# Startup store and load ordering, the split of the ELU work into halves with a new schedule, and the turning of the row maxima on the tensor engine

A Trainium2 kernel in raw Bass, reviewed for correctness before it was run.

## The reference

~~~python
import numpy as np
import jax
import jax.numpy as jnp
def _softmax(x, axis=-1):
    return jax.nn.softmax(x, axis=axis)
def _gelu(x):
    return jax.nn.gelu(x, approximate=True)
def _silu(x):
    return jax.nn.silu(x)
def _sigmoid(x):
    return jax.nn.sigmoid(x)
def _layernorm(x, axis=-1, eps=1e-05):
    m = jnp.mean(x, axis=axis, keepdims=True)
    v = jnp.var(x, axis=axis, keepdims=True)
    return (x - m) / jnp.sqrt(v + eps)
def _scatter_add(tgt, idx, src, axis=0):
    return tgt.at[idx].add(src)
def _segment_sum(src, seg, n):
    return jax.ops.segment_sum(src, seg, n)
kernel_name = 'mk_prb_d1_jaxref_r8_94a32c'
def setup_inputs(seed: int=0):
    np.random.seed(seed)
    _w = jnp.asarray
    def _L0_attn_setup():
        import jax, jax.numpy as jnp
        import numpy as np
        D_MODEL, N_QUERY, N_HEAD = (128, 2, 8)
        D_HEAD = D_MODEL // (N_QUERY * N_HEAD)
        KV = D_HEAD * N_HEAD
        def _reference_tuple_inner(x, Wq, Wk, Wv, memory, memory_norm, memory_weight):
            B, S, _ = x.shape
            QH = N_QUERY * N_HEAD
            scale = 1.0 / jnp.sqrt(jnp.float32(D_HEAD))
            q = x @ Wq
            k = x @ Wk
            v = x @ Wv
            q4 = q.reshape(B, S, QH, D_HEAD)
            k4 = jnp.repeat(k.reshape(B, S, N_HEAD, D_HEAD), N_QUERY, axis=2)
            v4 = jnp.repeat(v.reshape(B, S, N_HEAD, D_HEAD), N_QUERY, axis=2)
            scores = jnp.einsum('bsnd,btnd->bnst', q4, k4) * scale
            probs = jax.nn.softmax(scores, axis=-1)
            a_dot = jnp.einsum('bnst,btnd->bsnd', probs, v4)
            sigma_q = jax.nn.elu(q.reshape(B, S, N_QUERY, KV))
            num = sigma_q @ memory
            den = (sigma_q @ memory_norm)[..., None]
            a_mem = (num / den).reshape(B, S, QH, D_HEAD)
            sigma_k = jax.nn.elu(k)
            retrieved = sigma_k @ memory / (sigma_k @ memory_norm)[..., None]
            new_memory = memory + jnp.einsum('bsk,bsv->kv', sigma_k, v - retrieved)
            new_memory_norm = memory_norm + jnp.sum(sigma_k, axis=(0, 1))
            w = jax.nn.sigmoid(memory_weight)
            out = (a_dot * (1.0 - w) + a_mem * w).reshape(B, S, D_MODEL)
            return (out, new_memory, new_memory_norm)
        key = jax.random.key(seed)
        ks = jax.random.split(key, 6)
        B, S = (2, 256)
        x = jax.random.normal(ks[0], (B, S, D_MODEL), jnp.float32)
        Wq = jax.random.normal(ks[1], (D_MODEL, D_MODEL), jnp.float32) / np.sqrt(D_MODEL)
        Wk = jax.random.normal(ks[2], (D_MODEL, KV), jnp.float32) / np.sqrt(D_MODEL)
        Wv = jax.random.normal(ks[3], (D_MODEL, KV), jnp.float32) / np.sqrt(D_MODEL)
        memory = jax.random.normal(ks[4], (KV, KV), jnp.float32)
        memory_norm = jnp.ones((KV,), jnp.float32)
        memory_weight = jnp.ones((1,), jnp.float32)
        return {'x': x, 'Wq': Wq, 'Wk': Wk, 'Wv': Wv, 'memory': memory, 'memory_norm': memory_norm, 'memory_weight': memory_weight}
    _L0_attn_in = _L0_attn_setup()
    def _L0_ffn_setup():
        import jax, jax.numpy as jnp
        import numpy as np
        E, TOPK, R = (8, 2, 16)
        D, H, GH = (128, 16, 32)
        HD = D // H
        SCALE = HD ** (-0.5)
        def _svd_moe(x, Wm, U, S, V, b, idx, gates):
            main = jnp.einsum('bsd,od->bso', x, Wm)
            Ug, Sg, Vg = (U[idx], S[idx], V[idx])
            xv = jnp.einsum('bsd,bkrd->bksr', x, Vg)
            xvs = xv * Sg[:, :, None, :]
            eo = jnp.einsum('bksr,bkor->bkso', xvs, Ug)
            expert = jnp.einsum('bkso,bk->bso', eo, gates)
            return main + expert + b
        key = jax.random.key(seed)
        ks = jax.random.split(key, 32)
        B, S = (32, 257)
        inp = {'hidden_states': jax.random.normal(ks[0], (B, S, D), jnp.float32)}
        inp['gw1'] = jax.random.normal(ks[1], (GH, D), jnp.float32) * 0.02
        inp['gb1'] = jnp.zeros((GH,), jnp.float32)
        inp['gw2'] = jax.random.normal(ks[2], (E, GH), jnp.float32) * 0.02
        inp['gb2'] = jnp.zeros((E,), jnp.float32)
        i = 3
        for p in ('q', 'k', 'v', 'o'):
            inp[p + 'Wm'] = jax.random.normal(ks[i], (D, D), jnp.float32) * 0.02
            i += 1
            inp[p + 'U'] = jax.random.normal(ks[i], (E, D, R), jnp.float32) * 0.02
            i += 1
            inp[p + 'S'] = jax.random.normal(ks[i], (E, R), jnp.float32) * 0.1
            i += 1
            inp[p + 'V'] = jax.random.normal(ks[i], (E, R, D), jnp.float32) * 0.02
            i += 1
            inp[p + 'b'] = jnp.zeros((D,), jnp.float32)
        return inp
    _L0_ffn_in = _L0_ffn_setup()
    _d = {'L0_attn_x': _L0_attn_in['x'], 'L0_attn_Wq': _L0_attn_in['Wq'], 'L0_attn_Wk': _L0_attn_in['Wk'], 'L0_attn_Wv': _L0_attn_in['Wv'], 'L0_attn_memory': _L0_attn_in['memory'], 'L0_attn_memory_norm': _L0_attn_in['memory_norm'], 'L0_attn_memory_weight': _L0_attn_in['memory_weight'], 'L0_ffn_gw1': _L0_ffn_in['gw1'], 'L0_ffn_gb1': _L0_ffn_in['gb1'], 'L0_ffn_gw2': _L0_ffn_in['gw2'], 'L0_ffn_gb2': _L0_ffn_in['gb2'], 'L0_ffn_qWm': _L0_ffn_in['qWm'], 'L0_ffn_qU': _L0_ffn_in['qU'], 'L0_ffn_qS': _L0_ffn_in['qS'], 'L0_ffn_qV': _L0_ffn_in['qV'], 'L0_ffn_qb': _L0_ffn_in['qb'], 'L0_ffn_kWm': _L0_ffn_in['kWm'], 'L0_ffn_kU': _L0_ffn_in['kU'], 'L0_ffn_kS': _L0_ffn_in['kS'], 'L0_ffn_kV': _L0_ffn_in['kV'], 'L0_ffn_kb': _L0_ffn_in['kb'], 'L0_ffn_vWm': _L0_ffn_in['vWm'], 'L0_ffn_vU': _L0_ffn_in['vU'], 'L0_ffn_vS': _L0_ffn_in['vS'], 'L0_ffn_vV': _L0_ffn_in['vV'], 'L0_ffn_vb': _L0_ffn_in['vb'], 'L0_ffn_oWm': _L0_ffn_in['oWm'], 'L0_ffn_oU': _L0_ffn_in['oU'], 'L0_ffn_oS': _L0_ffn_in['oS'], 'L0_ffn_oV': _L0_ffn_in['oV'], 'L0_ffn_ob': _L0_ffn_in['ob']}
    _x0 = _d['L0_attn_x']
    _d['L0_attn_x'] = jax.random.normal(jax.random.fold_in(jax.random.key(seed), 1), (4, 1024, 128), dtype=_x0.dtype)
    del _x0
    return _d
def reference(L0_attn_x, L0_attn_Wq, L0_attn_Wk, L0_attn_Wv, L0_attn_memory, L0_attn_memory_norm, L0_attn_memory_weight, L0_ffn_gw1, L0_ffn_gb1, L0_ffn_gw2, L0_ffn_gb2, L0_ffn_qWm, L0_ffn_qU, L0_ffn_qS, L0_ffn_qV, L0_ffn_qb, L0_ffn_kWm, L0_ffn_kU, L0_ffn_kS, L0_ffn_kV, L0_ffn_kb, L0_ffn_vWm, L0_ffn_vU, L0_ffn_vS, L0_ffn_vV, L0_ffn_vb, L0_ffn_oWm, L0_ffn_oU, L0_ffn_oS, L0_ffn_oV, L0_ffn_ob):
    def _L0_attn_ref(x, Wq, Wk, Wv, memory, memory_norm, memory_weight):
        import jax, jax.numpy as jnp
        import numpy as np
        D_MODEL, N_QUERY, N_HEAD = (128, 2, 8)
        D_HEAD = D_MODEL // (N_QUERY * N_HEAD)
        KV = D_HEAD * N_HEAD
        def _reference_tuple_inner(x, Wq, Wk, Wv, memory, memory_norm, memory_weight):
            B, S, _ = x.shape
            QH = N_QUERY * N_HEAD
            scale = 1.0 / jnp.sqrt(jnp.float32(D_HEAD))
            q = x @ Wq
            k = x @ Wk
            v = x @ Wv
            q4 = q.reshape(B, S, QH, D_HEAD)
            k4 = jnp.repeat(k.reshape(B, S, N_HEAD, D_HEAD), N_QUERY, axis=2)
            v4 = jnp.repeat(v.reshape(B, S, N_HEAD, D_HEAD), N_QUERY, axis=2)
            scores = jnp.einsum('bsnd,btnd->bnst', q4, k4) * scale
            probs = jax.nn.softmax(scores, axis=-1)
            a_dot = jnp.einsum('bnst,btnd->bsnd', probs, v4)
            sigma_q = jax.nn.elu(q.reshape(B, S, N_QUERY, KV))
            num = sigma_q @ memory
            den = (sigma_q @ memory_norm)[..., None]
            a_mem = (num / den).reshape(B, S, QH, D_HEAD)
            sigma_k = jax.nn.elu(k)
            retrieved = sigma_k @ memory / (sigma_k @ memory_norm)[..., None]
            new_memory = memory + jnp.einsum('bsk,bsv->kv', sigma_k, v - retrieved)
            new_memory_norm = memory_norm + jnp.sum(sigma_k, axis=(0, 1))
            w = jax.nn.sigmoid(memory_weight)
            out = (a_dot * (1.0 - w) + a_mem * w).reshape(B, S, D_MODEL)
            return (out, new_memory, new_memory_norm)
        return _reference_tuple_inner(x, Wq, Wk, Wv, memory, memory_norm, memory_weight)[0]
    def _L0_ffn_ref(hidden_states, gw1, gb1, gw2, gb2, qWm, qU, qS, qV, qb, kWm, kU, kS, kV, kb, vWm, vU, vS, vV, vb, oWm, oU, oS, oV, ob):
        import jax, jax.numpy as jnp
        import numpy as np
        E, TOPK, R = (8, 2, 16)
        D, H, GH = (128, 16, 32)
        HD = D // H
        SCALE = HD ** (-0.5)
        def _svd_moe(x, Wm, U, S, V, b, idx, gates):
            main = jnp.einsum('bsd,od->bso', x, Wm)
            Ug, Sg, Vg = (U[idx], S[idx], V[idx])
            xv = jnp.einsum('bsd,bkrd->bksr', x, Vg)
            xvs = xv * Sg[:, :, None, :]
            eo = jnp.einsum('bksr,bkor->bkso', xvs, Ug)
            expert = jnp.einsum('bkso,bk->bso', eo, gates)
            return main + expert + b
        B, S, _ = hidden_states.shape
        pooled = hidden_states.mean(axis=1)
        h = jax.nn.relu(pooled @ gw1.T + gb1)
        logits = h @ gw2.T + gb2
        top_vals, top_idx = jax.lax.top_k(logits, TOPK)
        gates = jax.nn.softmax(top_vals, axis=-1)
        q = _svd_moe(hidden_states, qWm, qU, qS, qV, qb, top_idx, gates) * SCALE
        k = _svd_moe(hidden_states, kWm, kU, kS, kV, kb, top_idx, gates)
        v = _svd_moe(hidden_states, vWm, vU, vS, vV, vb, top_idx, gates)
        def shp(t):
            return t.reshape(B, S, H, HD).transpose(0, 2, 1, 3)
        q, k, v = (shp(q), shp(k), shp(v))
        attn = jax.nn.softmax(jnp.einsum('bhsd,bhtd->bhst', q, k), axis=-1)
        ctx = jnp.einsum('bhst,bhtd->bhsd', attn, v)
        ctx = ctx.transpose(0, 2, 1, 3).reshape(B, S, D)
        out = _svd_moe(ctx, oWm, oU, oS, oV, ob, top_idx, gates)
        return out
    x = L0_attn_x
    xn = _layernorm(x, axis=-1)
    x = x + _L0_attn_ref(xn, L0_attn_Wq, L0_attn_Wk, L0_attn_Wv, L0_attn_memory, L0_attn_memory_norm, L0_attn_memory_weight) + _L0_ffn_ref(xn, L0_ffn_gw1, L0_ffn_gb1, L0_ffn_gw2, L0_ffn_gb2, L0_ffn_qWm, L0_ffn_qU, L0_ffn_qS, L0_ffn_qV, L0_ffn_qb, L0_ffn_kWm, L0_ffn_kU, L0_ffn_kS, L0_ffn_kV, L0_ffn_kb, L0_ffn_vWm, L0_ffn_vU, L0_ffn_vS, L0_ffn_vV, L0_ffn_vb, L0_ffn_oWm, L0_ffn_oU, L0_ffn_oS, L0_ffn_oV, L0_ffn_ob)
    return x
_drawn_inputs = setup_inputs
def setup_inputs(seed=0):
    import zlib
    import numpy as np
    out = dict(_drawn_inputs(seed))
    spreads = {'L0_attn_memory_norm': (1.0, 0.2),
     'L0_ffn_gb1': (0.0, 2.0),
     'L0_ffn_gb2': (0.0, 0.8),
     'L0_ffn_qb': (0.0, 2.0),
     'L0_ffn_kb': (0.0, 2.0),
     'L0_ffn_vb': (0.0, 2.0),
     'L0_ffn_ob': (0.0, 2.0)}
    factors = {'L0_attn_Wk': 64.0,
     'L0_attn_Wv': 64.0,
     'L0_ffn_gw1': 64.0,
     'L0_ffn_gw2': 64.0,
     'L0_ffn_qWm': 8.0,
     'L0_ffn_qU': 8.0,
     'L0_ffn_qS': 8.0,
     'L0_ffn_qV': 8.0,
     'L0_ffn_kWm': 8.0,
     'L0_ffn_kU': 8.0,
     'L0_ffn_kS': 8.0,
     'L0_ffn_kV': 8.0,
     'L0_ffn_vWm': 8.0,
     'L0_ffn_vU': 29.547,
     'L0_ffn_vS': 29.948,
     'L0_ffn_vV': 28.057,
     'L0_ffn_oWm': 8.0,
     'L0_ffn_oU': 23.422,
     'L0_ffn_oS': 22.661,
     'L0_ffn_oV': 25.323}
    for name, (base, spread) in spreads.items():
        noise = np.random.default_rng([zlib.crc32(name.encode()), seed]).standard_normal(out[name].shape)
        drawn = base * np.exp(spread * noise) if base else spread * noise
        out[name] = jnp.asarray(drawn.astype(out[name].dtype))
    for name, factor in factors.items():
        out[name] = (out[name] * factor).astype(out[name].dtype)
    return out
~~~

## The kernel before

This version passed the check below.

Parts that the change does not touch are left out, as marked.

~~~python
import concourse.bass as bass
from concourse import mybir
from contextlib import ExitStack
FP32 = mybir.dt.float32
BF16 = mybir.dt.bfloat16
ALU = mybir.AluOpType
ACT = mybir.ActivationFunctionType
AX = mybir.AxisListType
def attention_mix_kernel(nc, x, w_attn, w_main, u_t, v_er, s_er, b_qkv, b_o, g_w1, g_b1, g_w2, g_b2,
                         mem_aug, mem_w, ident_in, before_in, out):
    B, S, D = x.shape
    E = g_w2.shape[1]
    GH = g_w1.shape[1]
    HD = 8
    NH = D // HD
    T = S // 128
    J = 4
    HG = NH // J
    RG = 2 * HG
    RU = 2 * RG
    NG = B * RG
    NU = 2 * NG
    HQ = S // 2
    ST = HQ // 128
    GC = J * HD
    MW = D // 2 + 1
    SCALE = float(HD) ** -0.5
    EPS = 1e-5
    PARTS = 3
    TWO_ONES = 1.0 + 0x3F80 / 2 ** 23
    KR = 6 * HD
    Q_RUNS = [(0, 3, 0), (3, 2, 0), (5, 1, 0)]
    K_RUNS = [(0, 3, 0), (3, 2, 1), (5, 1, 2)]
    LOADS = 2 * (len(Q_RUNS) + len(K_RUNS))
    SHIFTS = 8
    JOB = 16 * PARTS
    q_parts = nc.dram_tensor("q_parts", (NG, J, PARTS, HD, S), BF16, kind="Internal").ap()
    k_parts = nc.dram_tensor("k_parts", (NG, J, PARTS, HD, S), BF16, kind="Internal").ap()
    ctx = ExitStack()
    with ctx:
        def sb(name, shape, dt=FP32):
            return ctx.enter_context(nc.sbuf_tensor(name, shape, dt))
        def sem(name):
            return ctx.enter_context(nc.semaphore(name))
# ... lines 45 to 107 left out
        psum = ctx.enter_context(nc.psum_tensor("psum", [128, 8 * 512], FP32))
# ... lines 109 to 135 left out
        memory_full = sem("memory_full")
        memory_inv = sem("memory_inv")
        memory_taken = sem("memory_taken")
        gate_step = sem("gate_step")
        gate_exp = sem("gate_exp")
        neg_ready = sem("neg_ready")
        tanh_ready = sem("tanh_ready")
        elu_step = sem("elu_step")
        elu_ready = sem("elu_ready")
        first_step = sem("first_step")
        first_split = sem("first_split")
        split_step = sem("split_step")
        first_stored = sem("first_stored")
        q_stored = sem("q_stored")
        k_stored = sem("k_stored")
        x_step = sem("x_step")
        max_loaded = [sem("max_loaded_even"), sem("max_loaded_odd")]
        exp_loaded = sem("exp_loaded")
        shift_loaded = sem("shift_loaded")
        v_staged = sem("v_staged")
        scores_ready = sem("scores_ready")
        exp_done = sem("exp_done")
        pv_done = sem("pv_done")
        pv_evac = sem("pv_evac")
        ring_full = sem("ring_full")
        ring_free = sem("ring_free")
        maxima_turned = sem("maxima_turned")
        maxima_taken = sem("maxima_taken")
        heads_turned = sem("heads_turned")
# ... lines 165 to 176 left out
        ACT_TAKES = 14
        GATE_STEPS = 12
        TAKE = {"x": 1, "q": 3, "k": 5, "v": 7}
        def take(name, part):
            return TAKE[name] + part % 2 + 6 * (part // 2)
        LEAD = T + T // 2 + 1
        FIRST, LAST = -LEAD, NU * T
        PERIOD = 4 * T
        ROW = RU * T
        LOOP_FROM = T
        ROUNDS = (LAST - LEAD - LOOP_FROM) // PERIOD
        LOOP_TO = LOOP_FROM + ROUNDS * PERIOD
        END = LAST + T // 2
        RR = ROW // PERIOD
        WORK = 2 * PERIOD
# ... lines 192 to 209 left out
        PER_ROUND = entries_before[LOOP_FROM + PERIOD] - entries_before[LOOP_FROM]
        def pv_bank(unit):
            return bank(6 + unit % 2)
        def slot(e):
            return bank(2 + 2 * (e % 2), 2)
        FREE = (LAST - LEAD + 1) * J
# ... lines 216 to 222 left out
        TENSOR = {5: ("x", 0), 6: ("x", 1), 7: ("hidden", 0), 12: ("logits", 0), 13: ("q", 0), 14: ("q", 1),
                  15: ("k", 0), 20: ("gates", 0), 21: ("k", 1), 22: ("v", 0), 23: ("v", 1), 29: ("memory", 0),
                  30: ("memory", 1), 31: ("memory", 2), 37: ("memory", 3), 38: ("weights", 0), 39: ("q", 2),
                  45: ("q", 3), 46: ("k", 2), 47: ("k", 3), 53: ("v", 2), 54: ("v", 3), 55: ("turn", 0),
                  61: ("turn", 1), 62: ("out", 0), 63: ("out", 1)}
        TENSOR_0 = {-13: ("hidden", 0), -12: ("logits", 0), -10: ("memory", 0), -9: ("memory", 1),
                    -8: ("memory", 2), -7: ("memory", 3), -5: ("gates", 0), -3: ("weights", 0), -2: ("q", 2),
                    -1: ("q", 3), 4: ("k", 2), 5: ("k", 3), 6: ("v", 2), 7: ("v", 3)}
        VECTOR = {0: [[("norm", 0)], []], 1: [[("norm", 1)], []], 4: [[("norm", 2)], [("norm", 3)]],
                  7: [[("hidden", 0)], []], 12: [[("gate", 1)], [("gate", 2)]], 13: [[("gate", 3)], [("gate", 4)]],
                  14: [[("gate", 5)], [("gate", 6)]], 15: [[("gate", 7)], [("gate", 8)]],
                  16: [[("gate", 9)], [("gate", 10)]], 17: [[("gate", 11)], [("gate", 12)]],
                  18: [[], [("gate", 13)]], 20: [[("gates", 0)], []], 21: [[("elu", 0)], []],
                  22: [[("elu", 1)], []], 23: [[("ug", 0), ("ug", 1)], [("ug", 2), ("ug", 3)]],
                  29: [[("memory", 0)], []], 30: [[("memory", 1)], []], 31: [[("memory", 2)], []],
                  37: [[("memory", 3)], []], 38: [[("weights", 0)], []], 48: [[("share", 0)], []],
                  49: [[("share", 1)], []], 51: [[("share", 2)], []], 52: [[("share", 3)], []],
                  62: [[("out", 0)], []], 63: [[("out", 1)], []]}
        VECTOR_0 = {-13: [[("hidden", 0)], []], -12: [[("gate", 1)], [("gate", 2)]],
                    -11: [[("gate", 3)], [("gate", 4)]], -10: [[("memory", 0), ("gate", 5)], [("gate", 6)]],
                    -9: [[("memory", 1), ("gate", 7)], [("gate", 8)]],
                    -8: [[("memory", 2), ("gate", 9)], [("gate", 10)]],
                    -7: [[("memory", 3), ("gate", 11)], [("gate", 12)]], -6: [[("gate", 13)], []],
                    -5: [[("gates", 0)], []], -4: [[("ug", 0), ("ug", 1), ("ug", 2), ("ug", 3)], []],
                    -3: [[("weights", 0)], []]}
        SCALAR = {13: [("gate exp", 0)], 16: [("neg", 0)], 18: [("tanh", 0)], 19: [("exp", 0)], 40: [("gather", 0)],
                  41: [("gather", 1)], 43: [("gather", 2)], 44: [("gather", 3)]}
        SCALAR_0 = {-11: [("gate exp", 0)]}
        OF_OUTPUT = ("turn", "out", "share", "gather")
        def first_row(b):
            return isinstance(b, int) and b == 0
        def wanted(work, b, o):
            return (o if work[0] in OF_OUTPUT else b) is not None
        def tensor_work(m, b, o):
            work = (TENSOR_0 if first_row(b) else TENSOR).get(m)
            return work if work and wanted(work, b, o) else None
        def stream(eng, substep, last):
            def rounds(count, index):
                with eng.Fori(0, count) as i:
                    for s in range(LOOP_FROM, LOOP_FROM + PERIOD):
                        substep(s, lambda base, step: index(i) * step + base, None, None, None)
            def work(b, o, at):
                for m in range(WORK):
                    substep(LOOP_FROM + m, at, m, b, o)
            for s in range(FIRST, LOOP_FROM):
                substep(s, fixed, s, 0, None)
            work(1, None, fixed)
            rounds(RR - 2, lambda i: i + 2)
            with eng.Fori(1, B - 1) as b:
                work(b + 1, b - 1, lambda base, step: b * (RR * step) + base)
                rounds(RR - 2, lambda i: b * RR + i + 2)
            done = (B - 1) * RR
            work(None, B - 2, lambda base, step: base + done * step)
            rounds(ROUNDS - done - 2, lambda i: i + (done + 2))
            for s in range(LOOP_TO, END):
                substep(s, fixed, None, None, None)
            last()
        def load_operand(eng, dst, slot_no, parts, group, runs, done):
            for h in range(2):
                rows = parts[group].rearrange("(p h) c d s -> h (c d) p s", h=2)[h]
                for block, count, part in runs:
                    at = 64 * h + HD * block
                    cols = slice(h, J, 2) if dst.shape[2] == J else slice(0, 2)
                    eng.dma_start(dst[at:at + HD * count, slot_no, cols, :],
                                  rows[HD * part:HD * (part + count)]).then_inc(done, 16)
        def store_parts(eng, k, b, done):
            for c, part in enumerate((part_hi[:, k, :], part_mid[:, k % 2, :], part_lo[:, k % 2, :])):
                dst, at = ((q_parts, c), (k_parts, PARTS - 1 - c))[k % 2]
                first = b * RG + (k // 2) * HG
                groups = slice(first, first + HG) if isinstance(b, int) else bass.ds(first, HG)
                eng.dma_start(dst[groups, :, at, :, :].rearrange("g j d s -> (g j) d s"), part).then_inc(done, 16)
        WEIGHTS = [(w_m[:, :, :], w_main), (u_sb[:, :, :], u_t), (v_sb[:, :, :], v_er), (s_sb[:, :], s_er),
                   (gw1[:, :], g_w1), (gb1[:, :], g_b1), (gw2[:, :], g_w2), (mem_sb[:, :], mem_aug),
                   (before[:, :, :], before_in), (ob_row[:, :], b_o.partition_broadcast(128)),
                   (gb2[:, :], g_b2), (mw[:, 0:1], mem_w.partition_broadcast(128)), (bias[:, :], b_qkv)]
        block = ctx.enter_context(nc.Block())
        @block.sync
        def _(sp):
            for b in range(B):
                sp.dma_start(x_all[:, b * T:(b + 1) * T, :],
                             x[b].rearrange("(t p) d -> p t d", p=128)).then_inc(x_rest if b else x_first, 16)
            for k in range(2):
                sp.wait_ge(first_split, k + 1)
                store_parts(sp, k, 0, first_stored)
            sp.wait_ge(first_stored, 2 * JOB)
            sp.wait_ge(init_done, 3)
            for g in range(2):
                load_operand(sp, max_q, g, q_parts, g, Q_RUNS, max_loaded[g])
                load_operand(sp, max_k, g, k_parts, g, K_RUNS, max_loaded[g])
                if g == 0:
                    sp.wait_ge(exp_init, 3)
                    load_operand(sp, exp_q, 0, q_parts, 0, Q_RUNS, exp_loaded)
                    load_operand(sp, exp_k, 0, k_parts, 0, K_RUNS, exp_loaded)
            def place_shift(unit, g, at):
                sp.wait_ge(maxima_taken, at(unit + 1, 8))
                half = unit % 2
                for c, src in enumerate((shift_hi, shift_lo)):
                    for h in range(2):
                        row = 64 * h + KR + c
                        for p in range(2):
                            first = (2 * h + p) * ST
                            sp.dma_start(exp_q[row:row + 1, g % 2, p, half * HQ:(half + 1) * HQ],
                                         src[first:first + ST, half, :]).then_inc(shift_loaded, 16)
            place_shift(0, 0, fixed)
            def group(g, at):
                if g + 1 < NG:
                    sp.wait_ge(scores_ready, at(8 * T * g + 1, 32 * T))
                    load_operand(sp, exp_q, (g + 1) % 2, q_parts, at(g + 1, 4), Q_RUNS, exp_loaded)
                    load_operand(sp, exp_k, (g + 1) % 2, k_parts, at(g + 1, 4), K_RUNS, exp_loaded)
                place_shift(2 * g + 1, g, at)
                if g + 2 < NG:
                    sp.wait_ge(ring_full, at(entry["max", 2 * T * (g + 1) - LEAD] + 1, 2 * PER_ROUND))
                    if (g + 2) % HG == 0:
                        sp.wait_ge(q_stored, at(JOB * ((g + 2) // HG), JOB))
                        sp.wait_ge(k_stored, at(JOB * ((g + 2) // HG), JOB))
                    load_operand(sp, max_q, g % 2, q_parts, at(g + 2, 4), Q_RUNS, max_loaded[g % 2])
                    load_operand(sp, max_k, g % 2, k_parts, at(g + 2, 4), K_RUNS, max_loaded[g % 2])
                if g + 1 < NG:
                    place_shift(2 * g + 2, g + 1, at)
            group(0, fixed)
            turns = (NG - 3) // HG
            with sp.Fori(0, turns) as i:
                for g in range(1, 1 + HG):
                    group(g, lambda base, step: i * step + base)
            for g in range(1 + turns * HG, NG):
                group(g, fixed)
            for h in range(2):
                sp.wait_ge(out_summed, 2 * (B - 1) + h + 1)
                sp.dma_start(out[B - 1, h * HQ:(h + 1) * HQ].rearrange("(t p) d -> p t d", p=128),
                             mixed[:, h * ST:(h + 1) * ST, :]).then_inc(last_stored, 16)
            sp.wait_ge(last_stored, 32)
            sp.wait_ge(out_stored, 16 * (B - 1))
        @block.gpsimd
        def _(pool):
            pool.memset(half_power[:, :], -0.5).then_inc(init_step, 1)
            pool.wait_ge(init_step, 1)
            def first_root(part, k):
                pool.wait_ge(pow_in, k + 1)
                pool.tensor_tensor(rstd[:, 0, part], rstd[:, 1, part], half_power[:, part],
                                   ALU.pow).then_inc(pow_out, 1)
            first_root(slice(0, T), 0)
            pool.memset(gate_h[:, :], 0.0).then_inc(init_done, 1)
            pool.memset(max_q[:, :, :, :].bitcast(FP32), 0.0).then_inc(init_done, 1)
            pool.memset(max_k[:, :, :, :].bitcast(FP32), 0.0).then_inc(init_done, 1)
            pool.memset(v_now[:, :, :, :, :], 0.0).then_inc(init_step, 1)
            pool.wait_ge(init_step, 2)
            pool.memset(v_now[:, :, :, :, HD:HD + 1], 1.0).then_inc(init_done, 1)
            pool.memset(exp_q[:, :, :, :].bitcast(FP32), 0.0).then_inc(exp_init, 1)
            pool.memset(exp_k[:, :, :, :].bitcast(FP32), 0.0).then_inc(init_step, 1)
            pool.wait_ge(init_step, 3)
            for h in range(2):
                pool.memset(exp_k[64 * h + 32:64 * h + 64, :, h:J:2, :].bitcast(FP32),
                            TWO_ONES).then_inc(exp_init, 1)
                pool.wait_ge(exp_init, 2 + h)
            first_root(slice(T, B * T), 1)
            def split(k, b):
                q_or_k = (q_stored, k_stored)[k % 2]
                pool.wait_ge(hi_ready, b * 4 + (k + 1))
                pool.tensor_tensor(rest[:, :], full[:, k, :], part_hi[:, k, :], ALU.subtract)
                if isinstance(b, int) and b == 0:
                    pool.wait_ge(first_stored, 2 * JOB)
                else:
                    pool.wait_ge(q_or_k, b * (2 * JOB) + (k // 2 - 1) * JOB)
                pool.tensor_tensor(part_mid[:, k % 2, :], full[:, k, :], part_hi[:, k, :],
                                   ALU.subtract).then_inc(split_step, 1)
                n = 2 * k - 3
                pool.wait_ge(split_step, b * 8 + n)
                pool.tensor_tensor(part_lo[:, k % 2, :], rest[:, :], part_mid[:, k % 2, :],
                                   ALU.subtract).then_inc(split_step, 1)
                pool.wait_ge(split_step, b * 8 + (n + 1))
                pool.tensor_tensor(pass_on[:, 0:1], half_power[0:1, 0:1], half_power[0:1, 0:1], ALU.add)
                store_parts(pool, k, b, q_or_k)
            def add_memory(b):
                am = a_mem.rearrange("p t a c -> p t (a c)")
# ... lines 397 to 430 left out
        def _(act):
            act.dma_start(ident[:, :], ident_in).then_inc(w_first, 16)
            act.dma_start(w_a[:, :, :], w_attn).then_inc(w_first, 16)
            for dst, src in WEIGHTS:
                act.dma_start(dst, src).then_inc(w_loaded, 16)
            act.wait_ge(w_loaded, 16 * len(WEIGHTS))
            nc.scalar.activation(mw[:, 1:2], mw[:, 0:1], ACT.Exp, scale=-1.0).then_inc(gate_exp, 1)
            def empty(name, part, b, src):
                n = take(name, part)
                half = slice((part % 2) * HQ, (part % 2 + 1) * HQ)
                branch = part // 2
                if n == 3 and not first_row(b):
                    act.wait_ge(q_stored, b * (2 * JOB) - JOB)
                    act.wait_ge(k_stored, b * (2 * JOB) - JOB)
                    act.wait_ge(elu_ready, b)
                act.wait_ge(to_act, b * ACT_TAKES + n)
                if name == "x":
                    nc.scalar.activation(xnt[:, half], src, ACT.Identity,
                                         accum_out=pooled[:, part:part + 1]).then_inc(act_took, 1)
                elif name == "v":
                    tiles = slice((part % 2) * ST, (part % 2 + 1) * ST)
                    heads = v_all[:, bass.ds((b % 2) * RG + branch * HG, HG), tiles, :, :].rearrange(
                        "p g t j d -> p t g (j d)")
                    nc.scalar.activation(heads, src.rearrange("p (t g c) -> p t g c", t=ST, g=HG),
                                         ACT.Identity).then_inc(act_took, 1)
                else:
                    k = 2 * branch + (name == "k")
                    off = bias[:, k % 2:k % 2 + 1] if branch else 0.0
                    nc.scalar.activation(full[:, k, half], src, ACT.Identity, bias=off).then_inc(act_took, 1)
            def round_hi(name, part, b):
                k = 2 * (part // 2) + (name == "k")
                half = slice((part % 2) * HQ, (part % 2 + 1) * HQ)
                act.wait_ge(act_took, b * ACT_TAKES + take(name, part))
                done = nc.scalar.activation(part_hi[:, k, half], full[:, k, half], ACT.Identity)
                if part % 2:
                    done.then_inc(hi_ready, 1)
            def prepare(name, part, b, o):
                if name == "gate exp":
                    act.wait_ge(gate_step, b * GATE_STEPS + 2)
                    nc.scalar.activation(gate_e[:, :], logits[:, :], ACT.Exp,
                                         bias=gate_s[:, 0:1]).then_inc(gate_exp, 1)
                elif name == "neg":
                    act.wait_ge(act_took, b * ACT_TAKES + take("q", 1))
                    nc.scalar.activation(elu_a[:, :], full[:, 0, :], ACT.Relu, scale=-1.0).then_inc(neg_ready, 1)
                elif name == "tanh":
                    act.wait_ge(neg_ready, b + 1)
                    nc.scalar.activation(elu_t[:, :], elu_a[:, :], ACT.Tanh, scale=-0.5)
                elif name == "exp":
                    if not first_row(b):
                        act.wait_ge(x_step, b * 2)
                    nc.scalar.activation(elu_e[:, :], elu_a[:, :], ACT.Exp, scale=-1.0).then_inc(tanh_ready, 1)
                elif name == "gather":
                    gather(part, o)
            def gather(hg, o):
                done = nc.scalar.activation(
                    ctx_b[:, :, hg * GC:(hg + 1) * GC].rearrange("p (h t) c -> p h t c", h=2),
                    ctx_all[:, bass.ds((o % 2) * RU + (RU // 2 + 2 * hg), 2), :, :], ACT.Identity)
                if hg == HG - 1:
                    done.then_inc(ctx_gathered, 1)
            def empty_turned(h, o, src):
                act.wait_ge(ct_ready, o * 2 + (h + 1))
                nc.scalar.activation(ctx_t[:, h * HQ:(h + 1) * HQ], src, ACT.Identity,
                                     bias=bias[:, 2:3]).then_inc(ct_evac, 1)
            def stage_v(g, at):
                nc.scalar.activation(v_now[:, g % 2, :, :, 0:HD], v_all[:, at(g, 2) % (2 * RG), :, :, :],
                                     ACT.Identity).then_inc(v_staged, 1)
            def last():
                o = B - 1
                act.wait_ge(elu_ready, B)
                for hg in range(HG):
                    act.wait_ge(heads_taken, o * RU + RU // 2 + 2 * hg + 2)
                    gather(hg, o)
                for h in range(2):
                    empty_turned(h, o, bank(2 + h))
            def substep(s, at, m, b, o):
                unit = s // T - 1
                work = tensor_work(m, b, o)
                for j in range(J):
                    if has_scores(s):
                        if j == 0 and s >= 2:
                            act.wait_ge(pv_done, at(s - 1, PERIOD))
                        n = J * s + j
                        act.wait_ge(scores_ready, at(n + 1, J * PERIOD))
                        nc.scalar.activation(p_exp[:, s % 2, j, :], bank(score_bank[n]), ACT.Exp,
                                             scale=SCALE).then_inc(exp_done, 1)
                    if j == 1:
                        if s % (2 * T) == 2 and 0 <= s < LAST - 2 * T:
                            stage_v(s // (2 * T) + 1, at)
                        if work and work[0] in TAKE:
                            empty(*work, b, pv_bank(s // T + 1))
                        if work and work[0] == "turn":
                            empty_turned(work[1], o, pv_bank(s // T + 1))
                    if j == 3:
                        if work and work[0] in ("q", "k"):
                            round_hi(*work, b)
                        for name, part in (SCALAR_0 if first_row(b) else SCALAR).get(m, []):
                            if wanted((name, part), b, o):
                                prepare(name, part, b, o)
                if s % T == 0 and 0 <= unit < NU:
                    act.wait_ge(pv_done, at(s, PERIOD))
                    nc.scalar.activation(pv_sb[:, unit % 2, :], bank(6 + unit % 2),
                                         ACT.Identity).then_inc(pv_evac, 1)
            for n, name in enumerate(("x", "q", "k")):
                for h in range(2):
                    empty(name, h, 0, bank(2 + 2 * n + h))
                    if n:
                        round_hi(name, h, 0)
            for name in ("neg", "tanh", "exp"):
                prepare(name, 0, 0, None)
            for h in range(2):
                empty("v", h, 0, bank(h))
            act.wait_ge(act_took, 8)
            act.wait_ge(init_done, 4)
            stage_v(0, fixed)
            stream(act, substep, last)
        @block.tensor
        def _(pe):
            def taken(name, part, b, o):
                if name in TAKE:
                    pe.wait_ge(act_took, b * ACT_TAKES + take(name, part))
                elif name == "hidden":
                    pe.wait_ge(hidden_ready, b + 1)
                elif name == "logits":
                    pe.wait_ge(gate_step, b * GATE_STEPS + 1)
                elif name == "gates":
                    pe.wait_ge(scale_taken, b + 1)
                elif name == "memory":
# ... lines 558 to 562 left out
                elif name == "out":
                    pe.wait_ge(out_summed, o * 2 + (part + 1))
            def prepare(name, part, b, o, dst):
                h, branch = part % 2, part // 2
                if name == "x":
# ... lines 568 to 571 left out
                elif name in ("q", "k"):
# ... lines 573 to 575 left out
                    w = (w_now if branch else w_a)[:, int(name == "k"), :]
                    nc.tensor.matmul(dst, w, xnt[:, h * HQ:(h + 1) * HQ], start=True, stop=True).then_inc(to_act, 1)
                elif name == "v":
                    w = (w_now if branch else w_a)[:, 2, :]
# ... lines 580 to 592 left out
                elif name == "logits":
                    pe.wait_ge(hidden_ready, b + 1)
                    nc.tensor.matmul(dst[0:2 * GH, 128:128 + E], gate_h[:, :], gw2[:, :],
                                     start=True, stop=True).then_inc(logits_full, 1)
                elif name == "gates":
                    pe.wait_ge(gates_ready, b + 1)
                    nc.tensor.matmul(dst[:, 192:193], gate_rep[:, :, :].rearrange("b e r -> b (e r)"),
                                     ident[0:1, 0:1], start=True, stop=True).then_inc(gates_full, 1)
                elif name == "memory":
                    if first_row(b):
# ... lines 603 to 636 left out
            def substep(s, at, m, b, o):
                unit, kt = s // T, s % T
                def before(*places):
                    for place in places:
                        if m is not None and tensor_work(place, b, o):
                            return tensor_work(place, b, o)
                def rest_work():
# ... lines 644 to 649 left out
                    elif first_row(b) and unit < 0:
                        pe.wait_ge(act_took, take("k", 1))
                    prepare(*work, b, o, pv_bank(unit + 1))
                if tensor_work(m, b, o) and kt != T // 2:
                    rest_work()
                if has_out(s):
                    pe.wait_ge(pv_evac, at(unit, 4))
                    for t in range(ST):
                        last = nc.tensor.transpose(pv_bank(unit - 1)[:, t * 128:(t + 1) * 128],
                                                   pv_sb[:, (unit - 1) % 2, t * 128:(t + 1) * 128], ident[:, :])
                    last.then_inc(heads_turned, 1)
                def turn_maxima():
                    last_max = entry["max2", (unit + 2) * T - 1 - LEAD]
                    if unit >= 1:
                        pe.wait_ge(heads_taken, at(unit, 4))
                    pe.wait_ge(ring_free, at(last_max + 1, PER_ROUND))
                    nc.tensor.matmul(pv_bank(unit + 1)[0:16, 0:128], neg_max[:, (unit + 1) % 2, :], ident[:, :],
                                     start=True, stop=True).then_inc(maxima_turned, 1)
                def scores(j):
                    n = J * s + j
                    if emptied_by[n]:
                        pe.wait_ge(exp_done, at(emptied_by[n], J * PERIOD))
                    elif score_bank[n] >= 2:
                        pe.wait_ge(ring_free, n_entries)
                    g, half = unit // 2, unit % 2
                    if kt == 0 and j == 0:
                        if half == 0:
                            pe.wait_ge(exp_loaded, at(16 * LOADS * (g + 1), 32 * LOADS))
                        pe.wait_ge(shift_loaded, at(16 * SHIFTS * (unit + 1), 64 * SHIFTS))
                    nc.tensor.matmul(bank(score_bank[n]), exp_k[:, g % 2, j, kt * 128:(kt + 1) * 128],
                                     exp_q[:, g % 2, j // 2, half * HQ:(half + 1) * HQ],
                                     start=True, stop=True).then_inc(scores_ready, 1)
                def pv():
                    q = s - 1
                    u, t = q // T, q % T
                    pe.wait_ge(exp_done, at(J * s, J * PERIOD))
                    if t == 0 and before(*range(m - 2, m - 2 - T // 2, -1) if m is not None else ()):
                        taken(*before(*range(m - 2, m - 2 - T // 2, -1)), b, o)
                    if t == 0 and u % 2 == 0:
                        pe.wait_ge(v_staged, at(u // 2 + 1, 2))
                    for j in range(J):
                        last = nc.tensor.matmul(bank(6 + u % 2)[32 * j:32 * j + 32, :],
                                                v_now[:, (u // 2) % 2, t, j, :], p_exp[:, q % 2, j, :],
                                                start=(t == 0), stop=(t == T - 1))
                    last.then_inc(pv_done, 1)
                def maxima(h, kind):
# ... lines 696 to 699 left out
                    if half == 0 and mt == 0 and kind == "max":
                        pe.wait_ge(max_loaded[mg % 2], at(16 * LOADS * (mg // 2 + 1), 16 * LOADS))
                    q0 = half * HQ + t * 128
                    for c in range(2):
# ... lines 704 to 734 left out
        def _(dve):
            def variance(part, k):
# ... lines 737 to 743 left out
                dve.wait_ge(ln_step, 5 * k + 2)
                nc.vector.tensor_scalar(rstd[:, 1, part], bn_mv[:, part, 1], EPS, None, ALU.add).then_inc(pow_in, 1)
            def inverse_root(part, k):
                first, var, tmp = (rstd[:, i, part] for i in range(3))
# ... lines 748 to 781 left out
            dve.wait_ge(w_loaded, 16 * len(WEIGHTS))
            nc.vector.tensor_scalar(gw1[:, :], gw1[:, :], 1.0 / S, None, ALU.mult).then_inc(w_scaled, 1)
            dve.wait_ge(gate_exp, 1)
            nc.vector.tensor_scalar(mw[:, 1:2], mw[:, 1:2], 1.0, None, ALU.add).then_inc(w_scaled, 1)
            dve.wait_ge(w_scaled, 2)
            nc.vector.reciprocal(mw[:, 2:3], mw[:, 1:2]).then_inc(w_scaled, 1)
# ... lines 788 to 790 left out
            weighted = mem_sb[:, :].rearrange("p (a c) -> p a c", a=2)[:, :, 0:MW - 1]
            nc.vector.tensor_scalar(weighted, weighted, mw[:, 2:3], None, ALU.mult).then_inc(w_scaled, 1)
            def gate(i, b):
                if i == 1:
                    dve.wait_ge(logits_full, b + 1)
# ... lines 796 to 824 left out
                elif i == 13:
                    nc.vector.tensor_copy(gate_rep[:, :, :], gates[:, :].unsqueeze(2).to_broadcast(
                        [1, E, 128 // E])).then_inc(gates_ready, 1)
                if i <= GATE_STEPS:
# ... lines 829 to 831 left out
            def prepare(name, part, b, o, src):
                if name == "norm":
                    normalise(part, b)
                elif name == "hidden":
# ... lines 836 to 838 left out
                    nc.vector.tensor_scalar(gate_h[:, 0:1], src[0:GH, 0:1], gb1[:, 0:1], 0.0, ALU.add,
                                            ALU.max).then_inc(hidden_ready, 1)
                elif name == "gate":
                    gate(part, b)
                elif name == "gates":
                    dve.wait_ge(gates_full, b + 1)
                    nc.vector.tensor_scalar(gs[:, :], s_sb[:, :], src[:, 192:193], None,
                                            ALU.mult).then_inc(scale_taken, 1)
                elif name == "ug":
                    if part == 0:
                        dve.wait_ge(scale_taken, b + 1)
                    last = nc.vector.tensor_scalar(ug[:, part, :], u_sb[:, part, :], gs[:, part:part + 1], None,
                                                   ALU.mult)
                    if part == 3:
                        last.then_inc(ug_ready, 1)
                elif name == "elu" and part == 0:
                    dve.wait_ge(tanh_ready, b + 1)
                    nc.vector.scalar_tensor_tensor(elu_t[:, :], elu_e[:, :], 1.0, elu_t[:, :], ALU.add,
                                                   ALU.mult).then_inc(elu_step, 1)
                elif name == "elu":
                    dve.wait_ge(elu_step, b + 1)
                    nc.vector.scalar_tensor_tensor(elu_a[:, :], full[:, 0, :], 0.0, elu_t[:, :], ALU.max,
                                                   ALU.add).then_inc(elu_ready, 1)
                elif name == "memory":
                    num = src.rearrange("p (t n) -> p t n", t=2)[:, :, 0:2 * MW].rearrange(
                        "p t (a c) -> p t a c", a=2)
                    dve.wait_ge(memory_full, b * 4 + (part + 1))
                    nc.vector.reciprocal(mem_inv[:, part, :, :], num[:, :, :, MW - 1]).then_inc(memory_inv, 1)
                    dve.wait_ge(memory_inv, b * 4 + (part + 1))
# ... lines 868 to 875 left out
                elif name == "share":
                    if part == 0 and not first_row(o):
                        dve.wait_ge(out_stored, o * 16)
                    last = nc.vector.tensor_scalar(
                        mixed[:, :, part * GC:(part + 1) * GC].rearrange("p (h t) c -> p h t c", h=2),
                        ctx_all[:, bass.ds((o % 2) * RU + 2 * part, 2), :, :], mw[:, 3:4], None, ALU.mult)
                    if part == HG - 1:
                        last.then_inc(mix_ready, 1)
# ... lines 884 to 892 left out
            def substep(s, at, m, b, o):
# ... lines 894 to 903 left out
                def maximum(h, kind):
# ... lines 905 to 908 left out
                    nc.vector.tensor_reduce(neg_max[:, mu % 2, col:col + 1], slot(e), AX.X, ALU.max,
                                            negate=True).then_inc(ring_free, 1)
                if has_out(s):
                    heads = pv_bank(unit - 1).rearrange("p (t j c) -> p t j c", t=ST, j=J)
# ... lines 913 to 924 left out
                if has_shift(s):
                    turned = pv_bank(unit + 1)[0:16, 0:128]
                    dve.wait_ge(maxima_turned, at(unit + 2, 4))
                    if unit >= 1:
                        dve.wait_ge(shift_loaded, at(16 * SHIFTS * unit, 64 * SHIFTS))
# ... lines 930 to 939 left out
def kernel(**inputs):
# ... lines 941 to 945 left out
    E, D, R = a["ffn_qU"].shape
# ... lines 947 to 974 left out
    for name, v in arrays.items():
        v = np.ascontiguousarray(v)
        maps[f"in_{name}"] = v
        args.append(nc.dram_tensor(f"in_{name}", v.shape, mybir.dt.from_np(v.dtype), kind="ExternalInput").ap())
    out = nc.dram_tensor("out_0", a["attn_x"].shape, mybir.dt.float32, kind="ExternalOutput").ap()
# ... lines 980 to 983 left out
~~~

## The change

The change shortens the startup chain and evens out ScalarE's load. The q and k parts of the first row get their own store semaphores, so the first max_q load and the pool's later split each wait only for the store they depend on. The ELU's three activations are cut into 512-column halves spread over six substeps, and the vector steps that follow are moved to match. The row maxima are turned by a PE transpose instead of an fp32 matmul against the identity.

~~~diff
--- before.py
+++ after.py
@@ -144,9 +144,9 @@
         elu_ready = sem("elu_ready")
         first_step = sem("first_step")
         first_split = sem("first_split")
         split_step = sem("split_step")
-        first_stored = sem("first_stored")
+        first_stored = [sem("first_q_stored"), sem("first_k_stored")]
         q_stored = sem("q_stored")
         k_stored = sem("k_stored")
         x_step = sem("x_step")
         max_loaded = [sem("max_loaded_even"), sem("max_loaded_odd")]
@@ -231,10 +231,10 @@
         VECTOR = {0: [[("norm", 0)], []], 1: [[("norm", 1)], []], 4: [[("norm", 2)], [("norm", 3)]],
                   7: [[("hidden", 0)], []], 12: [[("gate", 1)], [("gate", 2)]], 13: [[("gate", 3)], [("gate", 4)]],
                   14: [[("gate", 5)], [("gate", 6)]], 15: [[("gate", 7)], [("gate", 8)]],
                   16: [[("gate", 9)], [("gate", 10)]], 17: [[("gate", 11)], [("gate", 12)]],
-                  18: [[], [("gate", 13)]], 20: [[("gates", 0)], []], 21: [[("elu", 0)], []],
-                  22: [[("elu", 1)], []], 23: [[("ug", 0), ("ug", 1)], [("ug", 2), ("ug", 3)]],
+                  18: [[], [("gate", 13)]], 20: [[("gates", 0)], []], 22: [[("elu", 0)], []],
+                  23: [[("elu", 1)], []], 28: [[("ug", 0), ("ug", 1)], [("ug", 2), ("ug", 3)]],
                   29: [[("memory", 0)], []], 30: [[("memory", 1)], []], 31: [[("memory", 2)], []],
                   37: [[("memory", 3)], []], 38: [[("weights", 0)], []], 48: [[("share", 0)], []],
                   49: [[("share", 1)], []], 51: [[("share", 2)], []], 52: [[("share", 3)], []],
                   62: [[("out", 0)], []], 63: [[("out", 1)], []]}
@@ -244,9 +244,10 @@
                     -8: [[("memory", 2), ("gate", 9)], [("gate", 10)]],
                     -7: [[("memory", 3), ("gate", 11)], [("gate", 12)]], -6: [[("gate", 13)], []],
                     -5: [[("gates", 0)], []], -4: [[("ug", 0), ("ug", 1), ("ug", 2), ("ug", 3)], []],
                     -3: [[("weights", 0)], []]}
-        SCALAR = {13: [("gate exp", 0)], 16: [("neg", 0)], 18: [("tanh", 0)], 19: [("exp", 0)], 40: [("gather", 0)],
+        SCALAR = {13: [("gate exp", 0)], 16: [("neg", 0)], 17: [("neg", 1)], 18: [("tanh", 0)],
+                  19: [("tanh", 1)], 20: [("exp", 0)], 21: [("exp", 1)], 40: [("gather", 0)],
                   41: [("gather", 1)], 43: [("gather", 2)], 44: [("gather", 3)]}
         SCALAR_0 = {-11: [("gate exp", 0)]}
         OF_OUTPUT = ("turn", "out", "share", "gather")
         def first_row(b):
@@ -302,18 +303,19 @@
                 sp.dma_start(x_all[:, b * T:(b + 1) * T, :],
                              x[b].rearrange("(t p) d -> p t d", p=128)).then_inc(x_rest if b else x_first, 16)
             for k in range(2):
                 sp.wait_ge(first_split, k + 1)
-                store_parts(sp, k, 0, first_stored)
-            sp.wait_ge(first_stored, 2 * JOB)
+                store_parts(sp, k, 0, first_stored[k])
             sp.wait_ge(init_done, 3)
-            for g in range(2):
-                load_operand(sp, max_q, g, q_parts, g, Q_RUNS, max_loaded[g])
-                load_operand(sp, max_k, g, k_parts, g, K_RUNS, max_loaded[g])
-                if g == 0:
-                    sp.wait_ge(exp_init, 3)
-                    load_operand(sp, exp_q, 0, q_parts, 0, Q_RUNS, exp_loaded)
-                    load_operand(sp, exp_k, 0, k_parts, 0, K_RUNS, exp_loaded)
+            sp.wait_ge(first_stored[0], JOB)
+            load_operand(sp, max_q, 0, q_parts, 0, Q_RUNS, max_loaded[0])
+            sp.wait_ge(first_stored[1], JOB)
+            load_operand(sp, max_k, 0, k_parts, 0, K_RUNS, max_loaded[0])
+            sp.wait_ge(exp_init, 3)
+            load_operand(sp, exp_q, 0, q_parts, 0, Q_RUNS, exp_loaded)
+            load_operand(sp, exp_k, 0, k_parts, 0, K_RUNS, exp_loaded)
+            load_operand(sp, max_q, 1, q_parts, 1, Q_RUNS, max_loaded[1])
+            load_operand(sp, max_k, 1, k_parts, 1, K_RUNS, max_loaded[1])
             def place_shift(unit, g, at):
                 sp.wait_ge(maxima_taken, at(unit + 1, 8))
                 half = unit % 2
                 for c, src in enumerate((shift_hi, shift_lo)):
@@ -379,9 +381,9 @@
                 q_or_k = (q_stored, k_stored)[k % 2]
                 pool.wait_ge(hi_ready, b * 4 + (k + 1))
                 pool.tensor_tensor(rest[:, :], full[:, k, :], part_hi[:, k, :], ALU.subtract)
                 if isinstance(b, int) and b == 0:
-                    pool.wait_ge(first_stored, 2 * JOB)
+                    pool.wait_ge(first_stored[k % 2], JOB)
                 else:
                     pool.wait_ge(q_or_k, b * (2 * JOB) + (k // 2 - 1) * JOB)
                 pool.tensor_tensor(part_mid[:, k % 2, :], full[:, k, :], part_hi[:, k, :],
                                    ALU.subtract).then_inc(split_step, 1)
@@ -464,22 +466,23 @@
                 done = nc.scalar.activation(part_hi[:, k, half], full[:, k, half], ACT.Identity)
                 if part % 2:
                     done.then_inc(hi_ready, 1)
             def prepare(name, part, b, o):
+                half = slice(part * HQ, (part + 1) * HQ)
                 if name == "gate exp":
                     act.wait_ge(gate_step, b * GATE_STEPS + 2)
                     nc.scalar.activation(gate_e[:, :], logits[:, :], ACT.Exp,
                                          bias=gate_s[:, 0:1]).then_inc(gate_exp, 1)
                 elif name == "neg":
                     act.wait_ge(act_took, b * ACT_TAKES + take("q", 1))
-                    nc.scalar.activation(elu_a[:, :], full[:, 0, :], ACT.Relu, scale=-1.0).then_inc(neg_ready, 1)
+                    nc.scalar.activation(elu_a[:, half], full[:, 0, half], ACT.Relu, scale=-1.0).then_inc(neg_ready, 1)
                 elif name == "tanh":
-                    act.wait_ge(neg_ready, b + 1)
-                    nc.scalar.activation(elu_t[:, :], elu_a[:, :], ACT.Tanh, scale=-0.5)
+                    act.wait_ge(neg_ready, b * 2 + (part + 1))
+                    nc.scalar.activation(elu_t[:, half], elu_a[:, half], ACT.Tanh, scale=-0.5)
                 elif name == "exp":
                     if not first_row(b):
                         act.wait_ge(x_step, b * 2)
-                    nc.scalar.activation(elu_e[:, :], elu_a[:, :], ACT.Exp, scale=-1.0).then_inc(tanh_ready, 1)
+                    nc.scalar.activation(elu_e[:, half], elu_a[:, half], ACT.Exp, scale=-1.0).then_inc(tanh_ready, 1)
                 elif name == "gather":
                     gather(part, o)
             def gather(hg, o):
                 done = nc.scalar.activation(
@@ -535,9 +538,10 @@
                     empty(name, h, 0, bank(2 + 2 * n + h))
                     if n:
                         round_hi(name, h, 0)
             for name in ("neg", "tanh", "exp"):
-                prepare(name, 0, 0, None)
+                for h in range(2):
+                    prepare(name, h, 0, None)
             for h in range(2):
                 empty("v", h, 0, bank(h))
             act.wait_ge(act_took, 8)
             act.wait_ge(init_done, 4)
@@ -662,10 +666,10 @@
                     last_max = entry["max2", (unit + 2) * T - 1 - LEAD]
                     if unit >= 1:
                         pe.wait_ge(heads_taken, at(unit, 4))
                     pe.wait_ge(ring_free, at(last_max + 1, PER_ROUND))
-                    nc.tensor.matmul(pv_bank(unit + 1)[0:16, 0:128], neg_max[:, (unit + 1) % 2, :], ident[:, :],
-                                     start=True, stop=True).then_inc(maxima_turned, 1)
+                    nc.tensor.transpose(pv_bank(unit + 1)[0:16, 0:128], neg_max[:, (unit + 1) % 2, :],
+                                        ident[:, :]).then_inc(maxima_turned, 1)
                 def scores(j):
                     n = J * s + j
                     if emptied_by[n]:
                         pe.wait_ge(exp_done, at(emptied_by[n], J * PERIOD))
@@ -851,9 +855,9 @@
                                                    ALU.mult)
                     if part == 3:
                         last.then_inc(ug_ready, 1)
                 elif name == "elu" and part == 0:
-                    dve.wait_ge(tanh_ready, b + 1)
+                    dve.wait_ge(tanh_ready, b * 2 + 2)
                     nc.vector.scalar_tensor_tensor(elu_t[:, :], elu_e[:, :], 1.0, elu_t[:, :], ALU.add,
                                                    ALU.mult).then_inc(elu_step, 1)
                 elif name == "elu":
                     dve.wait_ge(elu_step, b + 1)
~~~

## The check

The check is the build for the chip, then a run in the instruction-level simulator with its race detector on. The run must end, and the outputs must be finite and agree with the reference within bounds. The ways it can end:

A. it passes
B. a data race: two accesses to the same memory (SBUF, PSUM or DRAM) that nothing orders, a PSUM bank conflict among them
C. a semaphore race: a wait that different increments can meet, or an increment or clear that is not ordered with a wait and can change what the wait sees
D. deadlock or hang: instructions wait on each other for ever, whether the build finds the cycle, the simulator stops, or the run times out
E. NaN or inf turns up in an output or on the way
F. wrong values: finite, but they differ from the reference by more than the check allows
G. a read of memory that was never written or still holds another tile's data, or an access out of bounds
H. the build refuses the kernel: no space, an operand or instruction that the hardware rules do not allow, or a check of the builder such as low-precision accumulation
I. the chip stops the program with an error

## The review, before the run

**first_stored, counts.** `store_parts` issues three DMAs of 16 each, so each new semaphore ends at exactly JOB = 48. A wait for 48 therefore needs all three. No other DMA increments these semaphores in the code shown.

**first_stored, sync side.** `max_q` slot 0 reads `q_parts` after `sp.wait_ge(first_stored[0], JOB)`. `max_k` reads `k_parts` after `first_stored[1]`. The exp loads and the group 1 loads follow both waits on the same queue. `init_done` 3 still precedes the first write of `max_q`, and `exp_init` 3 precedes the exp loads. Each load semaphore still gets 12 DMAs, matching `16 * LOADS`.

**first_stored, pool side.** In row 0 `split` works on k = 2 and 3. Split 2 overwrites `part_mid[:, 0]` and `part_lo[:, 0]`, which only store 0 reads; split 3 overwrites index 1, which only store 1 reads. `first_stored[k % 2]` is the right one for each. `rest` was already written before this wait, so its order does not change.

**Lost transitive order.** Previously `q_stored` alone implied that both first stores had finished. In row 1 ScalarE overwrites `part_hi[:, 0]` and `part_hi[:, 1]`. At n == 3 it waits for both `q_stored` and `k_stored` at 2·48 − 48 = 48. Those imply splits 2 and 3, hence both first stores. Pool's row 1 splits 0 and 1 each wait for the semaphore of their own parity. This is closed.

**neg_ready and tanh_ready.** Each now rises by two per row. Tanh waits for `b * 2 + (part + 1)`, and the vector step waits for `b * 2 + 2`. For b = 0 the prologue runs neg 0, neg 1, tanh 0, tanh 1, exp 0, exp 1, giving two of each. For later rows substeps 16 to 21 give the same order. All increments of one semaphore come from ScalarE in order, so no wait has two possible sources.

**ELU buffers.** Exp reads `elu_a` halves that the tanh waits have already covered on the same engine. Tanh has no increment, as before; the exp of half 1 follows it in order and signals. By the q copy and the ELU activations of later rows, `elu_t`, `elu_e` and `full[:, 0]` are reused only after `act.wait_ge(elu_ready, b)` at n == 3. The two slices are [0, 512) and [512, 1024), and `full[:, 0]` is complete because both negs wait for `take("q", 1)`.

**Schedule and deadlock.** The tightest gap is exp 1 at ScalarE substep 21, j == 3, against `elu` 0 at the start of vector substep 22. ScalarE 21 needs the PE's scores of substep 21 and the k1 matmul. PE 21 needs vector work no later than substep 21. Vector steps such as `memory` already wait at their start for PE work of the same substep, so a dependency on the preceding substep closes no cycle. `elu_ready` comes at 23, before the PE's memory work at 29.

**ug moved to 28.** Its `gs` input is written at 20, and PE consumes `ug` for the weights at 38. The key 28 was free, and `ug` reads no PSUM bank.

**Transpose.** The operands are `neg_max` [128, 16] and `ident` [128, 128], and the output is [16, 128]. The old product `neg_max.T @ ident` has the same shape and value. The kernel already does fp32 transposes into the same kind of bank. The bank, the `heads_taken` and `ring_free` waits and the `maxima_turned` increment are unchanged. The page "PSUM — Partial Sum Buffer" in the Trainium skill says that a transpose's 4-byte data avoids the half-word pairing, and that an fp32 transpose sets the written bits. The next PV group starts with `start=(t == 0)`, which clears them.

**Numerics and space.** Halving an elementwise activation changes no value. The transpose copies the maxima. One more semaphore is used and no more SBUF.

**Least trusted.** Any use of `tanh_ready`, `neg_ready` or `first_stored` in the parts left out would need the new counts. The narrow 16-column transpose comes second. All the uses shown agree.

Chances: A 88, B 3, C 1, D 2, E 1, F 2, G 1, H 2, I 0.

Forecast: A.

## The result

The version passed the check.

## Which parts matter

Each of these was run through the same check:

- the change without its part at lines 666 to 855 (from `nc.tensor.matmul(pv_bank(unit + 1)[0:16, 0:128], neg_max[:, (unit + 1)`) of the kernel before: failed with a data race ("RaceCondition: Single-core race (core 0) / READ(elu_e) without proper synchronization with prior op WRITE(elu_e) which is Activation instruction #32, but this READ is only synchronized with Activation instructions through #31. / Prior Instruction I-930 : ACT Activation out=[dt.float32@elu_e_set+512:[[1024, 128], [1, 512]]] in=[dt.float32@elu_a_set+512:[[1024, 128], [1, 512]], 0, -1, 0] func=ActivationFunctionType.Exp  update:S[tanh_ready]++1")

## Why

**ELU halves and `tanh_ready`.** This is the only place a run decides. Each row now has two exp activations, one per 512-column half, and both increment `tanh_ready`. The vector step reads the whole of `elu_e[:, :]`, so its wait must cover both: `dve.wait_ge(tanh_ready, b * 2 + 2)`. That is 2 for row 0, 4 for row 1 and 8 for row 3, exactly the running total.

The run without the part at lines 666 to 855 kept `b + 1`, and failed with a data race. The tool names READ(elu_e) against an Exp activation that writes `elu_e_set+512`, the second half. The reader is "only synchronized with Activation instructions through #31" and the writer is #32: one increment short. By the code, in row 1 the old wait would ask for 2, a count that row 0 alone already supplies, so it would not hold that row's step back at all.

**`neg_ready`.** The same doubling is met by `act.wait_ge(neg_ready, b * 2 + (part + 1))`. Tanh of half `part` thus follows that half's neg, and exp, later on the same engine, reads what tanh's wait already covered. With `b + 1` left here, tanh 1 of row 0 would wait for 1, which neg 0 alone supplies (not run).

**Schedule.** ScalarE issues exp 1 at substep 21 and `("elu", 0)` moved to vector substep 22, so the full wait asks only for work of an earlier substep. Leaving it at 21 would make the vector engine's substep 21 wait for the end of ScalarE's substep 21. Whether that stalls or closes a cycle is not run, and the score ring's tables are left out. `("ug", ...)` at 28 still lies between `gates` at 20 and `weights` at 38.

**`first_stored`.** `store_parts` issues three DMAs of 16, so each new semaphore reaches exactly JOB = 48. `max_q` waits for index 0 and `max_k` for index 1; the exp and group 1 loads come after both. In the pool's row 0 splits, k = 2 reuses `part_mid` and `part_lo` at index 0 and k = 3 at index 1, so `first_stored[k % 2]` names the store that reads them. A swapped index would have named the other store. A threshold left at 2 * JOB would never be met (neither run).

**Reuse in row 1.** ScalarE waits for both `q_stored` and `k_stored` at 2·48 − 48 = 48 before it takes q. Each of those counts comes from a split that had waited for the first store of its own parity, so the finer waits together still cover both first stores.

**Transpose.** `neg_max[:, (unit + 1) % 2, :]` is [128, 16] and the output [16, 128], the shape the identity matmul gave. The waits and the `maxima_turned` increment are unchanged. The Trainium skill's "PSUM — Partial Sum Buffer" page confines the two-slots-at-a-time write to 1- and 2-byte elements, and these are fp32.

**Not settled.** The left-out part bundles the transpose with the vector wait, and the error concerns only the wait. No run isolates the transpose, the `first_stored` split or the schedule moves; for those only the pass and the code speak. Whether the change saves time is not shown.

## On a chip

The pass shows ordering and values in the simulator; whether the startup or the ELU substeps get faster on a chip rests on nothing shown. The PSUM page reports on trn2 that an fp32 transpose sets the written bits and that 1- and 2-byte transposes are the irregular ones, which supports the fp32 transpose, but nothing shown runs this 16-row output on a chip.

## The review in hindsight

The forecast was right. The deciding step was the count: "Each now rises by two per row. Tanh waits for `b * 2 + (part + 1)`, and the vector step waits for `b * 2 + 2`." The run with the old vector wait raced on exactly the access this count protects. Following the lost implication of `q_stored` through to row 1, and closing it with the pair of waits at n == 3, was also the right work.

There is one gap. The review lists `elu_e` among the buffers "reused only after `act.wait_ge(elu_ready, b)`", but does not mention the other guard printed directly above the write: `act.wait_ge(x_step, b * 2)`. That wait is unchanged and now stands before both exp halves, so nothing broke. What that wait protects is in lines left out. The caution about uses of the three semaphores in left-out lines was fair.

## What to carry to other kernels

When one producer instruction is cut into n pieces that each increment the same semaphore, recount every wait on it over all loop trips: a consumer of the whole buffer that relies on this semaphore alone must wait for n per trip. Here the run with the threshold left at the old count was reported as a race on the last piece; by the code, a later trip would not have waited for its own pieces at all. Check that the wait covers the whole range the consumer reads, and that a later trip's threshold is not already met by an earlier trip's increments.
